# A change to a kernel

A Trainium2 kernel in raw Bass. Each change is traced through the code before it is run; then its result is given, and at the end why.

## The inputs

From the reference program:

~~~python
kernel_name = 'mk_cond_resid_d4_seqx_r2_74f21f'
~~~

The reference program's inputs, by name, type and shape:

~~~text
x: float32 [2, 2048, 512]
cond_1024: float32 [2, 512]
L0_cond_base_layer: float32 [512, 512]
L0_cond_w1: float32 [512, 512]
L0_cond_b1: float32 [512]
L0_cond_w2: float32 [512, 8192]
L0_cond_b2: float32 [8192]
L0_cond_ln_g: float32 [512]
L0_cond_ln_b: float32 [512]
L1_cond_W_ih: float32 [512, 512]
L1_cond_W_hh: float32 [512, 512]
L1_cond_b_ih: float32 [512]
L1_cond_b_hh: float32 [512]
L2_cond_Wx: float32 [512, 2048]
L2_cond_Wh: float32 [512, 2048]
L2_cond_b: float32 [2048]
L3_cond_Wx: float32 [512, 2048]
L3_cond_Wh: float32 [512, 2048]
L3_cond_b: float32 [2048]
~~~

## The kernel

This version passes the check below. Parts that the changes do not touch are left out, as marked.

~~~python
from contextlib import ExitStack
import concourse.bass as bass
from concourse import mybir
F32 = mybir.dt.float32
BF16 = mybir.dt.bfloat16
ALU = mybir.AluOpType
ACT = mybir.ActivationFunctionType
AXX = mybir.AxisListType.X
P = 128
NB = 2
T = 2048
D = 512
NJ = 4
NH = 4
C = 32
RANK = 8
NG = 4
NM = NG * NH
EPS = 1e-5
PARTS = 3
ROWS = PARTS * NB
HB = NH * NB
GB = NM * NB
DMA = 16
# ... lines 25 to 42 stand in the diff
    names = " ".join("abcd"[:len(ap.shape) - 2])
    last = f"p {names} (n two) -> p {names} n two"
    return ap.bitcast(BF16).rearrange(last, two=2)[(slice(None),) * len(ap.shape) + (1,)]
class Memory:
    def __init__(self, nc, ctx):
        self.nc, self.ctx = nc, ctx
    def sb(self, name, shape, dt=F32):
        return self.ctx.enter_context(self.nc.sbuf_tensor(name, shape, dt))
    def ps(self, name):
        return self.ctx.enter_context(self.nc.psum_tensor(name, [P, 512], F32))
    def sem(self, name):
        return self.ctx.enter_context(self.nc.semaphore(name))
# ... lines 55 to 59 left out
GATE_RUNS = ((0, 0, 2), (2, 3, 1), (3, 2, 1))
NRUN = len(GATE_RUNS)
def load_gate_rows(eng, dst, src, sem):
    for to, of, n in GATE_RUNS:
        eng.dma_start(dst[:, D * to:D * (to + n)], src[:, D * of:D * (of + n)]).then_inc(sem, DMA)
def load_gate_blocked(eng, dst, src, sem):
    for to, of, n in GATE_RUNS:
        load_blocked(eng, dst[:, :, D * to:D * (to + n)], src[:, D * of:D * (of + n)], sem)
def load_gate_bias(eng, dst, src, sem):
    for to, of, n in GATE_RUNS:
        load_bias(eng, dst[:, NH * to:NH * (to + n)], src[D * of:D * (of + n)], sem)
def condition(nc, ins, keep, xw_dram):
    ident, cond_t, layer, wih_t, hterm = keep["ident"], keep["cond_t"], keep["layer"], keep["wih_t"], keep["hterm"]
# ... lines 73 to 75 left out
    with ExitStack() as ctx:
# ... lines 77 to 98 left out
        bank = [m.ps(f"cbank{i}") for i in range(6)]
# ... lines 100 to 103 left out
        s_bias = m.sem("c_bias")
# ... lines 105 to 107 left out
        s_out = m.sem("c_out")
        s_back = m.sem("c_back")
        s_pool = m.sem("c_pool")
        s_dve = m.sem("c_dve")
        s_act = m.sem("c_act")
        s_pe = m.sem("c_pe")
# ... lines 114 to 116 left out
        with nc.Block() as block:
# ... lines 118 to 145 left out
                done(dve.tensor_copy(cond_t[:, :, :], small[:, 0:HB].rearrange("p (h b) -> p h b", h=NH)), "cond_t")
# ... lines 147 to 193 left out
            def _(pool):
                pool.memset(ident[:, :], 0.0).then_inc(s_pool, 1)
                pool.memset(hid_t[:, :, :], 0.0).then_inc(s_pool, 1)
                pool.wait_ge(s_pool, 2)
                pool.affine_select(out=ident[:, :], in_=ident[:, :], compare_op=ALU.not_equal, fill=1.0,
                                   base=0, pattern=[[-1, P]], channel_multiplier=1).then_inc(s_pool, 1)
            @block.scalar
            def _(act):
                for n in range(NPIECE):
                    if n == NW2:
                        act.wait_ge(s_dve, V["variance"])
                        act.activation(stat[:, 3:4], stat[:, 2:3], ACT.Sqrt).then_inc(s_act, 1)
                        act.wait_ge(s_pool, 3)
                        act.wait_ge(s_w1, 2 * DMA)
                        act.wait_ge(s_pe, J_HID)
                        for h in range(NH):
                            act.activation(hid_t[:, h, 0:NB], small[:, 32 + NB * h:32 + NB * h + NB], ACT.Gelu,
                                           bias=b1_t[:, h:h + 1]).then_inc(s_act, 1)
                    if n >= NW2:
                        act.wait_ge(s_pe, J_XW + 2 * (n - NW2) + 1)
                    load_blocked(act, w2[n % NW2][:, :, :], ins["w2"][:, W2N * n:W2N * n + W2N], s_w2[n % NW2])
            @block.tensor
            def _(pe):
# ... lines 217 to 244 left out
                for ho in range(NH):
                    for h in range(NH):
                        mm = pe.matmul(small[:, 64 + NB * ho:64 + NB * ho + NB], block_cols(whh_t[:, h, :], ho),
                                       cond_t[:, h, :], start=(h == 0), stop=(h == NH - 1))
                mm.then_inc(s_pe, 1)
                for k in range(2 * NPIECE):
                    n, half = divmod(k, 2)
# ... lines 252 to 255 left out
                    for h in range(NH):
                        mm = pe.matmul(bank[4 + k % 2][:, :], hid_t[:, h, :],
# ... lines 258 to 260 left out
                pe.wait_ge(s_back, DMA)
                for k in range(NB * NH):
                    b, h = divmod(k, NH)
                    if k >= 4:
# ... lines 265 to 306 stand in the diff
            @block.sync
# ... lines 308 to 331 stand in the diff
                            s, n = evacuated((job - NBANK) % JOBS)
                            pe.wait_ge(s, at(u, STEPS, n - (STEPS if job < NBANK else 0)))
                            return bank[job % NBANK]
                        pe.wait_ge(s_rows[k], v * (NB * DMA) + NB * DMA)
                        for h in range(NH):
                            to = bank_of(J_T + h)
                            for n in range(NB * TR):
                                mm = pe.transpose(to[:, P * n:P * n + P], block_cols(rows[k][:, n // TR, n % TR, :], h),
# ... lines 340 to 342 left out
                        for ho in range(NH):
                            to = bank_of(J_L0 + ho)
                            for b in range(NB):
                                for h in range(NH):
                                    mm = pe.matmul(to[:, TILE * b:TILE * b + TILE], block_cols(layer[b][:, h, :], ho),
# ... lines 348 to 350 left out
                        pe.wait_ge(s_dve, at(u, STEPS, 2 * NH))
                        for ho in range(NH):
                            to = bank_of(J_L1 + ho)
                            for h in range(NH):
# ... lines 355 to 379 stand in the diff
                            act.wait_ge(s_pe, at(u, JOBS, J_T + h + 1))
                            act.copy(x_t[:, h, :], bank[(J_T + h) % NBANK][:, :]).then_inc(s_act, 1)
                        for h in range(NH):
                            act.wait_ge(s_pe, at(u, JOBS, J_L1 + h + 1))
                            for b in range(NB):
# ... lines 385 to 406 stand in the diff
                            dve.wait_ge(s_pe, at(u, JOBS, J_L0 + h + 1))
                            dve.tensor_tensor(sum_t[:, h, :], bank[(J_L0 + h) % NBANK][:, :], x_t[:, h, :],
                                              ALU.add).then_inc(s_dve, 1)
                            dve.wait_ge(s_dve, at(u, STEPS, 2 * h + 1))
                            dve.tensor_tensor(x0_t[:, h, :], sum_t[:, h, :], x_t[:, h, :], ALU.add).then_inc(s_dve, 1)
                        dve.wait_ge(s_x1st, u * DMA + DMA)
                        for h in range(NH):
                            dve.wait_ge(s_act, at(u, STEPS, NH + 2 * h + 2))
# ... lines 415 to 430 stand in the diff
    STEPS = 1 + PARTS * NS
    def by_tile(ap, s):
        return ap.rearrange("p (m s j c) -> p s j m c", m=NMS, s=NS, j=NJ)[:, s]
# ... lines 434 to 439 stand in the diff
            if h:
                pool.wait_ge(s_cut, STEPS * h)
            if h + 1 < NH:
# ... lines 443 to 447 left out
            pool.wait_ge(s_cut, STEPS * h + 1)
            for s in range(NS):
                pool.tensor_copy(parts[:, h, 1, :, s], by_tile(upper(rest), s)).then_inc(s_cut, 1)
# ... lines 451 to 517 stand in the diff
                    dve.memset(gates[l][:, :], 0.0).then_inc(s_init, 1)
                    dve.memset(gc[l][:, :], 0.0).then_inc(s_init, 1)
                    dve.wait_ge(s_init, before + 1)
                    dve.tensor_copy(part(st, 0), cond_t[:, :, :]).then_inc(s_init, 1)
                    dve.wait_ge(s_init, before + 4)
# ... lines 523 to 590 stand in the diff
                    w = wh[l][:, :, :, :, :, :, :].rearrange("p h k j s m c -> p h k j s (m c)")
                    for h in range(NH):
                        for k in range(PARTS):
                            for s in range(NS):
                                for j in range(NJ):
                                    mm = pe.matmul(gates[l][C * j:C * j + SPAN, 0:NMS * C], placed(state[l], h, s),
                                                   w[:, h, k, j, s, :],
                                                   start=(h == 0 and k == 0 and s == 0),
# ... lines 599 to 661 stand in the diff
                            act.wait_ge(S[l]["pre_o"], n)
# ... lines 663 to 725 stand in the diff
                            ifg = 3 * NH // NS
                            dve.wait_ge(s["xp"], n)
                            dve.wait_ge(s["mm"], n)
                            dve.transpose(gates_t[l][:, :, NS * NB:],
                                          gates[l][:, 0:NMS * C].rearrange("p (m c) -> p m c", c=C)
                                          ).then_inc(s["trans"], 1)
# ... lines 732 to 737 stand in the diff
                                              ALU.mult).then_inc(s["prod"], 1)
                            dve.wait_ge(s["prod"], n)
                            dve.tensor_tensor(gc[l][:, HB:], prod[l][:, 0:HB], prod[l][:, HB:],
# ... lines 741 to 745 left out
                            dve.wait_ge(s["h"], n)
                            dve.tensor_tensor(part(st, 1), part(st, 0), upper(part(st, 0)),
                                              ALU.subtract).then_inc(s["r1"], 1)
# ... lines 749 to 768 stand in the diff
        keep = {
            "ident": m.sb("ident", [P, P]),
# ... lines 771 to 792 stand in the diff
    "W_ih": "L1_cond_W_ih", "W_hh": "L1_cond_W_hh", "b_ih": "L1_cond_b_ih", "b_hh": "L1_cond_b_hh",
    "Wx2": "L2_cond_Wx", "Wh2": "L2_cond_Wh", "b_l2": "L2_cond_b",
    "Wx3": "L3_cond_Wx", "Wh3": "L3_cond_Wh", "b_l3": "L3_cond_b",
}
def kernel(**inputs):
# ... lines 798 to 801 left out
    arrays, ins = {}, {}
    for short, name in NAMES.items():
        a = np.ascontiguousarray(inputs[name])
        arrays[f"in_{short}"] = a
        ins[short] = nc.dram_tensor(f"in_{short}", a.shape, mybir.dt.from_np(a.dtype), kind="ExternalInput").ap()
# ... lines 807 to 810 left out
~~~

## The check

Each version is built for the chip and then run in the instruction-level simulator with its race detector on. The run must end, and the outputs must be finite and agree with the reference within bounds. A version can fail by a data race, a semaphore race, a deadlock, NaN or inf, wrong values, a read of memory that it has not written, or a refusal by the build. The simulator fills memory that was never written with NaN and refuses most reads of bytes that still belong to an earlier tile. The race detector takes semaphore waits and drains, with what follows from them, as order. Queue order serves between TensorE's matmuls and transposes, except in the row-tile case below; on another engine it does not order a compute instruction's write after an earlier compute instruction's read, whatever the distance. It also counts as data races, when nothing orders them, two engines on one PSUM bank and 32-partition quadrant, reads included; two matmuls from different row tiles of one tiling mode into one bank and quadrant; and two Pool instructions in which different Q7 cores both read or both write the same 16 partitions, the cores being counted from each operand's start partition. A wait on an engine's compute instruction covers its earlier compute instructions. Most reads of SBUF or PSUM bytes last written under another tensor's name are refused, padding included.

## Change 1, to the kernel above

~~~diff
--- before.py
+++ after.py
@@ -25,18 +25,16 @@
 TILE = 256
 NTILE = T // TILE
 TCOL = NB * TILE
-HALF = NTILE // 2
-CH = 64
+CH = 16
 NCH = T // CH
-CCOL = NB * CH
-QB = 512 // CCOL
-NQ = NM // QB
+TOK = NB * CH
+QM = NM // 4
+QN = QM * C
 NS = 2
 NMS = NM // NS
 SPAN = PARTS * NS * NB
-assert QB == NH
-LATE = HALF * TILE // CH
 KEEP_WARM = 12
+assert TOK == C and CH == 4 * NH
 def block_cols(ap, h):
     return ap[:, P * h:P * h + P]
 def upper(ap):
@@ -265,42 +263,33 @@
                         pe.wait_ge(s_dve, V[f"layer{k - 4}"])
                     pe.matmul(bank[k % 4][:, :], block_cols(xab[:, b, 0:D], h), xab[:, b, D:2 * D],
                               start=True, stop=True).then_inc(s_pe, 1)
-def front(nc, ins, keep, x1_dram, xp_dram, first, project, pool_stream=None):
-    ident, layer, wih_t, hterm, bias = keep["ident"], keep["layer"], keep["wih_t"], keep["hterm"], keep["bias"][0]
+def front(nc, ins, keep, x1_dram, pool_stream, cut_done, wx2):
+    ident, layer, wih_t, hterm = keep["ident"], keep["layer"], keep["wih_t"], keep["hterm"]
     TR = TILE // P
     with ExitStack() as ctx:
         m = Memory(nc, ctx)
-        rows = [m.sb(f"rows{i}_{first}", [P, NB, TR, D]) for i in range(2)]
-        x_t = m.sb(f"x_t_{first}", [P, NH, TCOL])
-        sum_t = m.sb(f"sum_t_{first}", [P, NH, TCOL])
-        x0_t = m.sb(f"x0_t_{first}", [P, NH, TCOL])
-        tanh_t = m.sb(f"tanh_t_{first}", [P, NH, TCOL])
-        x1_t = m.sb(f"x1_t_{first}", [P, NH, NB, TILE])
-        wx = keep["wx2"]
-        if project:
-            xp = m.sb("xp_stage", [P, TILE, GB])
+        rows = [m.sb(f"rows{i}", [P, NB, TR, D]) for i in range(2)]
+        x_t = m.sb("x_t", [P, NH, TCOL])
+        x0_t = m.sb("x0_t", [P, NH, TCOL])
+        sum_t = tanh_t = m.sb("sum_t", [P, NH, TCOL])
+        x1_t = m.sb("x1_t", [P, NH, NB, TILE])
         NBANK = 4
-        bank = [m.ps(f"pbank{i}_{first}") for i in range(NBANK)]
-        s_wx = m.sem(f"p_wx_{first}")
-        s_rows = [m.sem(f"p_rows{i}_{first}") for i in range(2)]
-        s_x1st = m.sem(f"p_x1st_{first}")
-        s_xpst = m.sem(f"p_xpst_{first}")
-        s_pe = m.sem(f"p_pe_{first}")
-        s_act = m.sem(f"p_act_{first}")
-        s_dve = m.sem(f"p_dve_{first}")
-        J_T, J_L0, J_L1, J_XP = 0, NH, 2 * NH, 3 * NH
-        JOBS = 3 * NH + (NM if project else 0)
-        STEPS = 3 * NH + (NM // 2 if project else 0)
+        bank = [m.ps(f"pbank{i}") for i in range(NBANK)]
+        s_wx = m.sem("p_wx")
+        s_rows = [m.sem(f"p_rows{i}") for i in range(2)]
+        s_x1st = m.sem("p_x1st")
+        s_pe = m.sem("p_pe")
+        s_act = m.sem("p_act")
+        s_dve = m.sem("p_dve")
+        J_T, J_L0, J_L1 = 0, NH, 2 * NH
+        STEPS = JOBS = 3 * NH
         assert JOBS % NBANK == 0
         def evacuated(k):
             if k < J_L0:
                 return s_act, k + 1
             if k < J_L1:
                 return s_dve, 2 * (k - J_L0) + 1
-            if k < J_XP:
-                return s_act, NH + 2 * (k - J_L1) + 2
-            mblk = k - J_XP
-            return (s_act if mblk % 2 else s_dve), 3 * NH + mblk // 2 + 1
+            return s_act, NH + 2 * (k - J_L1) + 2
         def at(u, per_tile, n):
             return u * per_tile + (per_tile + n)
         with nc.Block() as block:
@@ -308,24 +297,22 @@
             def _(sp):
                 def load_rows(u):
                     for b in range(NB):
-                        src = ins["x"][b, bass.ds((first + u) * TILE, TILE), :].rearrange("(r p) d -> p r d", p=P)
+                        src = ins["x"][b, bass.ds(u * TILE, TILE), :].rearrange("(r p) d -> p r d", p=P)
                         sp.dma_start(rows[u % 2][:, b, :, :], src).then_inc(s_rows[u % 2], DMA)
                 load_rows(0)
-                if project:
-                    load_gate_blocked(sp, wx[:, :, :], ins["Wx2"], s_wx)
-                for u in range(1, HALF):
+                for u in range(1, NTILE):
                     if u >= 2:
                         sp.wait_ge(s_pe, at(u - 2, JOBS, J_L0))
                     load_rows(u)
-                sp.wait_ge(s_x1st, (HALF + 1) * DMA)
-                if project:
-                    sp.wait_ge(s_xpst, (HALF + 1) * DMA)
-            if pool_stream:
-                block.gpsimd(pool_stream)
+                sp.wait_ge(*cut_done)
+                load_gate_blocked(sp, wx2[:, :, :], ins["Wx2"], s_wx)
+                sp.wait_ge(s_x1st, (NTILE + 1) * DMA)
+                sp.wait_ge(s_wx, NRUN * DMA)
+            block.gpsimd(pool_stream)
             @block.tensor
             def _(pe):
                 pe.sem_inc(s_pe, JOBS)
-                with pe.Fori(0, HALF // 2) as v:
+                with pe.Fori(0, NTILE // 2) as v:
                     for k in range(2):
                         u = 2 * v + k
                         def bank_of(job):
@@ -355,25 +342,11 @@
                                 mm = pe.matmul(to[:, :], block_cols(wih_t[:, h, :], ho), x0_t[:, h, :],
                                                start=(h == 0), stop=(h == NH - 1))
                             mm.then_inc(s_pe, 1)
-                        if project:
-                            pe.wait_ge(s_dve, at(u, STEPS, 3 * NH))
-                            pe.wait_ge(s_wx, NRUN * DMA)
-                            for mblk in range(NM):
-                                g, ho = divmod(mblk, NH)
-                                to = bank_of(J_XP + mblk)
-                                for h in range(NH):
-                                    mm = pe.matmul(to[:, :], block_cols(wx[:, h, D * g:D * g + D], ho),
-                                                   x1_t[:, h, :, :].rearrange("p b t -> p (b t)"),
-                                                   start=(h == 0), stop=(h == NH - 1))
-                                mm.then_inc(s_pe, 1)
-            def xp_block(mblk):
-                return xp[:, :, NB * mblk:NB * mblk + NB].rearrange("p t b -> p b t")
             @block.scalar
             def _(act):
                 act.sem_inc(s_act, STEPS)
                 act.sem_inc(s_x1st, DMA)
-                act.sem_inc(s_xpst, DMA)
-                with act.Fori(0, HALF // 2) as v:
+                with act.Fori(0, NTILE // 2) as v:
                     for k in range(2):
                         u = 2 * v + k
                         for h in range(NH):
@@ -385,22 +358,12 @@
                                 cols = slice(TILE * b, TILE * b + TILE)
                                 act.activation(tanh_t[:, h, cols], bank[(J_L1 + h) % NBANK][:, cols], ACT.Tanh,
                                                bias=hterm[:, h, b:b + 1]).then_inc(s_act, 1)
-                        if project:
-                            act.wait_ge(s_xpst, u * DMA + DMA)
-                            for mblk in range(1, NM, 2):
-                                act.wait_ge(s_pe, at(u, JOBS, J_XP + mblk + 1))
-                                act.activation(xp_block(mblk),
-                                               bank[(J_XP + mblk) % NBANK][:, :].rearrange("p (b t) -> p b t", b=NB),
-                                               ACT.Identity, bias=bias[:, mblk:mblk + 1]).then_inc(s_act, 1)
                         act.wait_ge(s_dve, at(u, STEPS, STEPS))
-                        act.wait_ge(s_act, at(u, STEPS, STEPS))
-                        act.dma_start(x1_dram[:, :, :, bass.ds((first + u) * TILE, TILE)], x1_t[:, :, :, :]).then_inc(s_x1st, DMA)
-                        if project:
-                            act.dma_start(xp_dram[:, bass.ds((first + u) * TILE, TILE), :], xp[:, :, :]).then_inc(s_xpst, DMA)
+                        act.dma_start(x1_dram[:, :, :, bass.ds(u * TILE, TILE)], x1_t[:, :, :, :]).then_inc(s_x1st, DMA)
             @block.vector
             def _(dve):
                 dve.sem_inc(s_dve, STEPS)
-                with dve.Fori(0, HALF // 2) as v:
+                with dve.Fori(0, NTILE // 2) as v:
                     for k in range(2):
                         u = 2 * v + k
                         for h in range(NH):
@@ -415,16 +378,9 @@
                             dve.tensor_tensor(x1_t[:, h, :, :], x0_t[:, h, :].rearrange("p (b t) -> p b t", b=NB),
                                               tanh_t[:, h, :].rearrange("p (b t) -> p b t", b=NB),
                                               ALU.add).then_inc(s_dve, 1)
-                        if project:
-                            dve.wait_ge(s_xpst, u * DMA + DMA)
-                            for mblk in range(0, NM, 2):
-                                dve.wait_ge(s_pe, at(u, JOBS, J_XP + mblk + 1))
-                                dve.tensor_scalar(xp_block(mblk),
-                                                  bank[(J_XP + mblk) % NBANK][:, :].rearrange("p (b t) -> p b t", b=NB),
-                                                  bias[:, mblk:mblk + 1], None, ALU.add).then_inc(s_dve, 1)
 def recurrent_weights(m, name):
     return m.sb(name, [P, NH, PARTS, NJ, NS, NMS, C], BF16)
-def cut_weights(m, source, parts, buffers, name):
+def cut_weights(m, source, parts, buffers, name, after=None):
     *raw, rest = buffers
     s_raw = [m.sem(f"{name}_raw{i}") for i in range(2)]
     s_cut = m.sem(f"{name}_cut")
@@ -434,6 +390,8 @@
     def stream(pool):
         def load(h):
             load_gate_rows(pool, raw[h % 2], source[P * h:P * h + P, :], s_raw[h % 2])
+        if after:
+            pool.wait_ge(*after)
         load(0)
         for h in range(NH):
             w = raw[h % 2]
@@ -451,67 +409,93 @@
                 pool.tensor_tensor(parts[:, h, 2, :, s], by_tile(rest, s), by_tile(upper(rest), s),
                                    ALU.subtract).then_inc(s_cut, 1)
     return stream, (s_cut, STEPS * NH)
-def recurrence(nc, ins, keep, x1_dram, xp_dram, out):
-    ident, cond_t, (bias2, bias3) = keep["ident"], keep["cond_t"], keep["bias"]
+LAG = 2
+class Chunk:
+    def __init__(self, a, par, layers, proj2=False, proj3=False, rows=False, carry=False):
+        self.a, self.par, self.layers = a, par, layers
+        self.proj2, self.proj3, self.rows, self.carry = proj2, proj3, rows, carry
+        self.number = 2 * a + par if isinstance(a, int) else None
+        self.first3 = self.number == LAG - 1
+        self.last2 = self.number is not None and self.number + 2 >= NCH
+    def at(self, d=0):
+        return self.a * 2 + (self.par + d)
+    def slot(self, d=0):
+        return (self.par + d) % 2
+    def half(self, d=0):
+        return self.a + (self.par + d) // 2
+    def count(self, l, s):
+        return self.a * (2 * CH) + ((self.par - LAG * l) * CH + s + 1)
+    def quarters(self, d, q):
+        return self.a * 8 + (4 * (self.par + d) + q + 1)
+    def reused(self, d, q):
+        return self.number is None or self.quarters(d, q) > 2
+def recurrence(nc, ins, keep, x1_dram, out):
+    cond_t = keep["cond_t"]
     L2, L3 = 0, 1
+    PAIR = (L2, L3)
     with ExitStack() as ctx:
         m = Memory(nc, ctx)
-        wh = [keep["wh2"], recurrent_weights(m, "wh3")]
+        wh = [keep["wh2"], keep["wh3"]]
         wx = [keep["wx2"], m.sb("wx3", [P, NH, NG * D])]
-        cut3, wh3_cut = cut_weights(m, ins["Wh3"], wh[L3], [wx[L3][:, i, :] for i in range(3)], "wh3")
-        xp = keep["xp"]
-        x1, x2, x2_before, y = (keep["chunks"][:, i] for i in range(4))
-        y_rows = m.sb("y_rows", [CCOL, D])
-        gates_t = [m.sb(f"gates_t{l}", [P, NMS, NS * NB + C]) for l in (L2, L3)]
-        pre = [m.sb(f"pre{l}", [P, GB]) for l in (L2, L3)]
-        sig = [m.sb(f"sig{l}", [P, 3 * HB]) for l in (L2, L3)]
-        gc = [m.sb(f"gc{l}", [P, 2 * HB]) for l in (L2, L3)]
-        prod = [m.sb(f"prod{l}", [P, 2 * HB]) for l in (L2, L3)]
-        tanh_c = [m.sb(f"tanh_c{l}", [P, HB]) for l in (L2, L3)]
-        state = [m.sb(f"state{l}", [P, NH, SPAN + NB * (NS - 1)]) for l in (L2, L3)]
-        gates = [m.ps(f"gates{l}") for l in (L2, L3)]
-        bias_cols = m.sb("bias_cols", [P, NQ, QB * CCOL])
-        bank = [m.ps(f"rbank{i}") for i in range(NQ)]
-        rows = m.ps("rrows")
+        bias = keep["bias_all"]
+        x1p = m.sb("x1p", [P, 2, NH, NB, CH])
+        x1r = m.sb("x1r", [P, 2, NH, NB, CH])
+        x2 = m.sb("x2", [P, 2, NH, NB, CH])
+        y = m.sb("y", [P, 2, NH, NB, CH])
+        y_rows = m.sb("y_rows", [P, 2, NH * C])
+        turned = [m.sb(f"turned{l}", [P, 2, QM, TOK]) for l in PAIR]
+        xp = [m.sb(f"xp{l}", [P, 2, CH, GB]) for l in PAIR]
+        gates_t = [m.sb(f"gates_t{l}", [P, NMS, NS * NB + C]) for l in PAIR]
+        pre = [m.sb(f"pre{l}", [P, GB]) for l in PAIR]
+        sig = [m.sb(f"sig{l}", [P, 3 * HB]) for l in PAIR]
+        gc = [m.sb(f"gc{l}", [P, 2 * HB]) for l in PAIR]
+        prod = [m.sb(f"prod{l}", [P, 2 * HB]) for l in PAIR]
+        tanh_c = [m.sb(f"tanh_c{l}", [P, HB]) for l in PAIR]
+        state = [m.sb(f"state{l}", [P, NH, SPAN + NB * (NS - 1)]) for l in PAIR]
+        gates = [m.ps(f"gates{l}") for l in PAIR]
+        proj = [[m.ps(f"proj{l}_{i}") for i in range(2)] for l in PAIR]
         unused = m.ps("runused")
-        names = ("mm", "xp", "trans", "pre", "pre_o", "g", "prod", "c", "tanh", "h", "r1", "r2", "res")
-        S = [{n: m.sem(f"r{l}_{n}") for n in names} for l in (L2, L3)]
+        names = ("mm", "xp", "trans", "pre", "pre_o", "g", "prod", "c", "tanh", "h", "r1", "r2", "res",
+                 "proj", "turn", "ready")
+        S = [{n: m.sem(f"r{l}_{n}") for n in names} for l in PAIR]
         s_wx3 = m.sem("r_wx3")
         s_init = m.sem("r_init")
-        s_bias = m.sem("r_bias")
-        s_xp = m.sem("r_xp")
-        s_q = m.sem("r_q")
-        s_qd = m.sem("r_qd")
-        s_keep = m.sem("r_keep")
-        s_yt = m.sem("r_yt")
+        s_x1p = [m.sem(f"r_x1p{i}") for i in range(2)]
+        s_x1r = [m.sem(f"r_x1r{i}") for i in range(2)]
         s_yr = m.sem("r_yr")
-        s_out = m.sem("r_out")
-        s_lx1 = [m.sem(f"r_lx1_{i}") for i in range(2)]
-        s_lmm = m.sem("r_lmm")
-        s_lcopy = m.sem("r_lcopy")
-        s_lstore = m.sem("r_lstore")
-        late_x1 = (x2_before, y)
-        stage = xp[L3]
+        s_out = [m.sem(f"r_out{i}") for i in range(2)]
+        OUT = NJ * DMA
         def part(st, k):
             first = NS * NB * k + NB * (NS - 1)
             return st[:, :, first:first + NB]
         def placed(st, h, s):
             first = NB * (NS - 1 - s)
             return upper(st[:, h:h + 1, first:first + SPAN]).rearrange("p o n -> p (o n)")
-        def load_chunk(eng, c):
-            eng.dma_start(xp[L2][:, :, :], xp_dram[:, bass.ds(c * CH, CH), :]).then_inc(s_xp, DMA)
-            eng.dma_start(x1[:, :, :, :], x1_dram[:, :, :, bass.ds(c * CH, CH)]).then_inc(s_xp, DMA)
-        def load_late_x1(eng, chunk, i):
-            eng.dma_start(late_x1[i], x1_dram[:, :, :, bass.ds(chunk * CH, CH)]).then_inc(s_lx1[i], DMA)
+        def load_x1(eng, dst, slot, chunk, sem):
+            eng.dma_start(dst[:, slot], x1_dram[:, :, :, bass.ds(chunk * CH, CH)]).then_inc(sem[slot], DMA)
+        def chunks(eng, emit, end=NCH - 1):
+            emit(Chunk(0, 0, (L2,), proj2=True))
+            emit(Chunk(0, 1, (L2,), proj2=True, proj3=True))
+            emit(Chunk(1, 0, PAIR, proj2=True, proj3=True))
+            with eng.Fori(1, (end - 1) // 2) as v:
+                emit(Chunk(v, 1, PAIR, proj2=True, proj3=True, rows=True, carry=True))
+                emit(Chunk(v + 1, 0, PAIR, proj2=True, proj3=True, rows=True, carry=True))
+            for c in range(end, NCH):
+                emit(Chunk(c // 2, c % 2, PAIR, proj2=c + 1 < NCH, proj3=True, rows=True, carry=True))
+            emit(Chunk(NCH // 2, 0, (L3,), proj3=True, rows=True, carry=True))
+            emit(Chunk(NCH // 2, 1, (L3,), rows=True))
+        def last_of_quarter(s):
+            return s % NH == NH - 1
         with nc.Block() as block:
             @block.sync
             def _(sp):
-                load_chunk(sp, 0)
-                for i in range(2):
-                    load_late_x1(sp, LATE + i, i)
+                for k in range(2):
+                    load_x1(sp, x1p, k, k, s_x1p)
+                load_x1(sp, x1r, 0, 0, s_x1r)
+                load_gate_blocked(sp, wx[L3][:, :, :], ins["Wx3"], s_wx3)
             @block.vector
             def _(dve):
-                for l in (L2, L3):
+                for l in PAIR:
                     st = state[l]
                     before = 6 * l
                     dve.memset(st[:, :, :], 0.0).then_inc(s_init, 1)
@@ -523,68 +507,31 @@
                     dve.tensor_tensor(part(st, 1), part(st, 0), upper(part(st, 0)), ALU.subtract).then_inc(s_init, 1)
                     dve.wait_ge(s_init, before + 5)
                     dve.tensor_tensor(part(st, 2), part(st, 1), upper(part(st, 1)), ALU.subtract).then_inc(s_init, 1)
-            @block.gpsimd
-            def _(pool):
-                pool.memset(bias_cols[:, :, :], 0.0).then_inc(s_bias, 1)
-                pool.wait_ge(s_bias, 1)
-                for mblk in range(NM):
-                    cols = bias_cols[:, mblk // QB, CCOL * (mblk % QB):CCOL * (mblk % QB) + CCOL]
-                    pool.tensor_scalar(cols, cols, bias3[:, mblk:mblk + 1], None, ALU.add).then_inc(s_bias, 1)
-        def residual(eng, l, step):
-            src, dst = ((x1, x2), (x2_before, y))[l]
-            eng.tensor_tensor(dst[:, :, :, bass.ds(step, 1)], src[:, :, :, bass.ds(step, 1)],
-                              part(state[l], 0).rearrange("p h (b o) -> p h b o", o=1),
-                              ALU.add).then_inc(S[l]["res"], 1)
-        class Turn:
-            def __init__(self, c, layers=(), project=True, rows=True):
-                self.c, self.layers, self.project, self.rows = c, layers, project, rows
-                self.first = isinstance(c, int) and c == 0
-        def turns(eng, emit):
-            emit(Turn(0, (L2,), project=False, rows=False))
-            emit(Turn(1, (L2, L3), rows=False))
-            with eng.Fori(2, NCH) as c:
-                emit(Turn(c, (L2, L3)))
-            emit(Turn(NCH, (L3,)))
-            emit(Turn(NCH + 1, (), project=False))
-        def rounds(eng, t, body, late=None, peel=False):
-            if not t.layers:
-                return
-            if t.first:
-                def two_chunks(v, last=False):
-                    for k in range(2 * NQ):
-                        i, r = divmod(k, NQ)
-                        step = 2 * NQ * v + k
-                        body(step + 1, step)
-                        if late:
-                            late(LATE + 2 * v + i, i, r, step + 1, last)
-                loops = CH // (2 * NQ)
-                assert LATE + 2 * loops == NCH
-                with eng.Fori(0, loops - peel) as v:
-                    two_chunks(v)
-                if peel:
-                    two_chunks(loops - 1, last=True)
-                return
-            with eng.Fori(0, CH) as step:
-                body(t.c * CH + step + 1, step)
         with nc.Block() as block:
             @block.sync
             def _(sp):
-                def turn(t):
-                    if L2 in t.layers and not t.first:
-                        sp.wait_ge(S[L2]["res"], t.c * CH + 1)
-                        load_chunk(sp, t.c)
-                    if t.first:
-                        sp.wait_ge(*wh3_cut)
-                        load_gate_blocked(sp, wx[L3][:, :, :], ins["Wx3"], s_wx3)
-                        sp.wait_ge(s_lstore, (NCH - LATE) * DMA + DMA)
+                def store(d, t):
+                    sp.wait_ge(s_yr, t.at(d + 1))
+                    i = t.slot(d)
+                    for j in range(NJ):
+                        to = out[:, bass.ds(t.at(d) * CH, CH), :].rearrange("b t (h j c) -> j b t h c", j=NJ, c=C)[j]
+                        sp.dma_start(to, y_rows[C * j:C * j + C, i, :].rearrange("(b t) (h c) -> b t h c", b=NB, c=C)
+                                     ).then_inc(s_out[i], DMA)
+                def emit(t):
+                    if L2 in t.layers and t.proj2:
+                        sp.wait_ge(S[L2]["res"], t.count(L2, 0))
+                        load_x1(sp, x1r, t.slot(1), t.at(1), s_x1r)
+                        if not t.last2:
+                            sp.wait_ge(S[L2]["proj"], t.quarters(0, 3))
+                            load_x1(sp, x1p, t.slot(2), t.at(2), s_x1p)
                     if t.rows:
-                        sp.wait_ge(s_yr, t.c - 1)
-                        for b in range(NB):
-                            to = out[b, bass.ds((t.c - 2) * CH, CH), :]
-                            sp.dma_start(to, y_rows[CH * b:CH * b + CH, :]).then_inc(s_out, DMA)
-                sp.sem_inc(s_out, NB * DMA)
-                turns(sp, turn)
-                sp.wait_ge(s_out, (NCH + 1) * NB * DMA)
+                        store(-3, t)
+                for i in range(2):
+                    sp.sem_inc(s_out[i], OUT)
+                chunks(sp, emit, end=NCH - 3)
+                store(-1, Chunk(NCH // 2, 2, ()))
+                for i in range(2):
+                    sp.wait_ge(s_out[i], (NCH // 2 + 1) * OUT)
             @block.tensor
             def _(pe):
                 def matmuls(l):
@@ -599,63 +546,58 @@
                                                    stop=(h == NH - 1 and k == PARTS - 1 and s == NS - 1),
                                                    tile_position=(0, C * j), skip_group_check=True)
                     return mm
-                def turn(t):
-                    if t.project:
-                        pe.wait_ge(S[L2]["res"], t.c * CH + 1)
-                        pe.wait_ge(s_wx3, NRUN * DMA)
-                        for k in range(NQ):
-                            if k == NQ - 1 and t.rows:
-                                pe.wait_ge(S[L3]["res"], t.c * CH + 1)
-                            for mblk in range(QB * k, QB * k + QB):
-                                to = bank[k][:, CCOL * (mblk % QB):CCOL * (mblk % QB) + CCOL]
-                                for h in range(NH):
-                                    mm = pe.matmul(to, wx[L3][:, h, P * mblk:P * mblk + P],
-                                                   x2[:, h, :, :].rearrange("p b t -> p (b t)"),
-                                                   start=(h == 0), stop=(h == NH - 1))
-                            mm.then_inc(s_q, 1)
-                    if t.rows:
-                        if not t.project:
-                            pe.wait_ge(S[L3]["res"], t.c * CH + 1)
-                        for h in range(NH):
-                            mm = pe.transpose(rows[0:CCOL, P * h:P * h + P], y[:, h, :, :].rearrange("p b t -> p (b t)"),
-                                              ident[:, :])
-                        mm.then_inc(s_yt, 1)
-                    def one(n, step):
+                def project(l, t, d, q, h):
+                    i = t.slot(d)
+                    if h == 0:
+                        if q == 0 and l == L2:
+                            pe.wait_ge(s_x1p[i], (t.half(d) + 1) * DMA)
+                        if q == 0 and l == L3:
+                            pe.wait_ge(S[L2]["res"], t.at(d + 1) * CH + 1)
+                        if t.reused(d, q):
+                            pe.wait_ge(S[l]["turn"], t.quarters(d, q) - 2)
+                    tokens = (x1p if l == L2 else x2)[:, i, h, :, :].rearrange("p b t -> p (b t)")
+                    w = wx[l][:, h, :].rearrange("p (m j c) -> p j m c", j=NJ, c=C)
+                    for j in range(NJ):
+                        mm = pe.matmul(proj[l][q % 2][C * j:C * j + C, 0:QN], tokens, w[:, j, QM * q:QM * q + QM, :],
+                                       start=(h == 0), stop=(h == NH - 1),
+                                       tile_position=(0, C * j), skip_group_check=True)
+                    if h == NH - 1:
+                        mm.then_inc(S[l]["proj"], 1)
+                def keep_warm():
+                    for k in range(KEEP_WARM):
+                        for j in range(NJ):
+                            pe.matmul(unused[C * j:C * j + 24, 0:P], wh[L2][:, 0, 0, j, 0, 0, 0:24],
+                                      wh[L2][:, 0, 0, j, 0, 0:P // C, :].rearrange("p m c -> p (m c)"),
+                                      start=True, stop=True, tile_position=(0, C * j), skip_group_check=True)
+                def emit(t):
+                    for s in range(CH):
+                        q, h = divmod(s, NH)
                         for l in t.layers:
-                            pe.wait_ge(S[l]["r2"], n)
+                            pe.wait_ge(S[l]["r2"], t.count(l, s))
                             matmuls(l).then_inc(S[l]["mm"], 1)
-                        if t.layers == (L3,):
-                            for k in range(KEEP_WARM):
-                                pe.matmul(unused[:, :], wh[L2][:, 0, 0, 0, 0, 0:P // C, :].rearrange("p m c -> p (m c)"),
-                                          wh[L2][:, 0, 0, 0, :, :, :].rearrange("p s m c -> p (s m c)"),
-                                          start=True, stop=True)
-                    def late(chunk, i, r, n, last):
-                        if r == 0:
-                            pe.wait_ge(s_lx1[i], (n - 1 - NQ * i) * (DMA // (2 * NQ)) + DMA)
-                        pe.wait_ge(s_lcopy, n)
-                        for mblk in range(QB * r, QB * r + QB):
-                            to = bank[r][:, CCOL * (mblk % QB):CCOL * (mblk % QB) + CCOL]
-                            for h in range(NH):
-                                mm = pe.matmul(to, wx[L2][:, h, P * mblk:P * mblk + P],
-                                               late_x1[i][:, h, :, :].rearrange("p b t -> p (b t)"),
-                                               start=(h == 0), stop=(h == NH - 1))
-                        mm.then_inc(s_lmm, 1)
-                    rounds(pe, t, one, late)
-                    if t.first:
-                        pe.wait_ge(s_lcopy, CH + NQ)
-                        pe.wait_ge(*wh3_cut)
-                turns(pe, turn)
+                            if l == L2 and t.proj2:
+                                project(L2, t, 1, q, h)
+                            if l == t.layers[-1] and t.proj3:
+                                if t.first3 and s == 0:
+                                    pe.wait_ge(s_wx3, NRUN * DMA)
+                                project(L3, t, -1, q, h)
+                        if len(t.layers) == 1:
+                            keep_warm()
+                first = Chunk(0, 0, ())
+                for q in range(4):
+                    for h in range(NH):
+                        project(L2, first, 0, q, h)
+                chunks(pe, emit)
             @block.scalar
             def _(act):
-                def turn(t):
-                    if t.project:
-                        act.wait_ge(s_qd, t.c * (NQ))
-                    if L2 in t.layers:
-                        act.wait_ge(s_xp, t.c * (2 * DMA) + 2 * DMA)
-                    def one(n, step):
+                def emit(t):
+                    for s in range(CH):
                         for l in t.layers:
-                            act.copy(gates_t[l][:, :, 0:NS * NB], xp[l][:, bass.ds(step, 1), :].rearrange(
-                                "p o (m b) -> p (o m) b", b=NS * NB)).then_inc(S[l]["xp"], 1)
+                            if s == 0:
+                                act.wait_ge(S[l]["ready"], t.quarters(-LAG * l, 3))
+                            act.copy(gates_t[l][:, :, 0:NS * NB], xp[l][:, t.slot(), s, :].rearrange(
+                                "p (m b) -> p m b", b=NS * NB)).then_inc(S[l]["xp"], 1)
+                            n = t.count(l, s)
                             act.wait_ge(S[l]["pre"], n)
                             act.activation(sig[l][:, 0:2 * HB], pre[l][:, 0:2 * HB], ACT.Sigmoid)
                             act.activation(gc[l][:, 0:HB], pre[l][:, 2 * HB:3 * HB], ACT.Tanh).then_inc(S[l]["g"], 1)
@@ -663,63 +605,76 @@
                             act.activation(sig[l][:, 2 * HB:], pre[l][:, 3 * HB:], ACT.Sigmoid)
                             act.wait_ge(S[l]["c"], n)
                             act.activation(tanh_c[l][:, :], gc[l][:, HB:], ACT.Tanh).then_inc(S[l]["tanh"], 1)
-                    def late(chunk, i, r, n, last):
-                        act.wait_ge(s_lmm, n)
-                        if r == 0:
-                            act.wait_ge(s_lstore, (n - 1) * (DMA // NQ) + DMA)
-                        for mblk in range(QB * r, QB * r + QB):
-                            step = act.activation(stage[:, :, NB * mblk:NB * mblk + NB].rearrange("p t b -> p b t"),
-                                                  bank[r][:, CCOL * (mblk % QB):CCOL * (mblk % QB) + CCOL].rearrange(
-                                                      "p (b t) -> p b t", b=NB),
-                                                  ACT.Identity, bias=bias2[:, mblk:mblk + 1])
-                        step.then_inc(s_lcopy, 1)
-                        if r == NQ - 1:
-                            if not last:
-                                load_late_x1(act, chunk + 2, i)
-                            act.wait_ge(s_lcopy, n + NQ)
-                            act.dma_start(xp_dram[:, bass.ds(chunk * CH, CH), :], stage[:, :, :]).then_inc(s_lstore, DMA)
-                    if t.first:
-                        act.sem_inc(s_lcopy, NQ)
-                        act.sem_inc(s_lstore, DMA)
-                    rounds(act, t, one, late, peel=True)
-                act.sem_inc(S[L3]["g"], CH)
-                act.sem_inc(S[L3]["tanh"], CH)
-                turns(act, turn)
+                chunks(act, emit)
             @block.gpsimd
             def _(pool):
-                def turn(t):
-                    if t.first:
-                        cut3(pool)
-                        return
-                    def one(n, step):
-                        for l in t.layers:
-                            pool.wait_ge(S[l]["h"], n)
-                            residual(pool, l, step)
-                    rounds(pool, t, one)
+                def residual(l, t, s):
+                    i = t.slot()
+                    src, dst = (x1r, x2) if l == L2 else (x2, y)
+                    pool.wait_ge(S[l]["r2"], t.count(l, s) + 1)
+                    pool.tensor_tensor(dst[:, i, :, :, s:s + 1], src[:, i, :, :, s:s + 1],
+                                       part(state[l], 0).rearrange("p h (b o) -> p h b o", o=1),
+                                       ALU.add).then_inc(S[l]["res"], 1)
+                def add_bias(l, t, d, q):
+                    pool.wait_ge(S[l]["turn"], t.quarters(d, q))
+                    to = xp[l][:, t.slot(d), :, NB * QM * q:NB * QM * q + NB * QM]
+                    pool.tensor_tensor(to.rearrange("p t (m b) -> p m b t", b=NB),
+                                       turned[l][:, q % 2, :, :].rearrange("p m (b t) -> p m b t", b=NB),
+                                       bias[l][:, QM * q:QM * q + QM, :].rearrange("p m (b t) -> p m b t", b=NB),
+                                       ALU.add).then_inc(S[l]["ready"], 1)
+                def emit(t):
+                    if L2 in t.layers:
+                        pool.wait_ge(s_x1r[t.slot()], (t.half() + 1) * DMA)
+                    for s in range(CH):
+                        if t.carry and s == 0:
+                            add_bias(L3, t, -2, 3)
+                        if t.layers == PAIR and t.proj3 and s and s % NH == 0:
+                            add_bias(L3, t, -1, s // NH - 1)
+                        if t.proj2 and last_of_quarter(s):
+                            add_bias(L2, t, 1, s // NH)
+                        if t.layers != PAIR and t.proj3 and last_of_quarter(s):
+                            add_bias(L3, t, -1, s // NH)
+                        for l in t.layers[::-1]:
+                            residual(l, t, s)
                 pool.sem_inc(S[L2]["res"], 1)
-                pool.sem_inc(S[L3]["res"], CH + 1)
-                turns(pool, turn)
+                pool.sem_inc(S[L3]["res"], 1)
+                for q in range(4):
+                    add_bias(L2, Chunk(0, 0, ()), 0, q)
+                chunks(pool, emit)
             @block.vector
             def _(dve):
-                def turn(t):
-                    if t.project:
-                        for k in range(NQ):
-                            dve.wait_ge(s_q, (t.c - 1) * (NQ) + (k + 1))
-                            dve.tensor_tensor(xp[L3][:, :, GB // NQ * k:GB // NQ * k + GB // NQ].rearrange("p t n -> p n t"),
-                                              bank[k][:, :].rearrange("p (n t) -> p n t", t=CH),
-                                              bias_cols[:, k, :].rearrange("p (n t) -> p n t", t=CH),
-                                              ALU.add).then_inc(s_qd, 1)
-                    if t.rows:
-                        dve.wait_ge(s_yt, t.c - 1)
-                        dve.wait_ge(s_out, (t.c - 1) * (NB * DMA))
-                        dve.tensor_copy(y_rows[:, :], rows[0:CCOL, :]).then_inc(s_yr, 1)
-                    if t.project:
-                        dve.wait_ge(S[L2]["res"], t.c * CH + 1)
-                        dve.tensor_copy(x2_before[:, :, :, :], x2[:, :, :, :]).then_inc(s_keep, 1)
-                    def one(n, step):
+                def turn(l, t, d, q):
+                    n = t.quarters(d, q)
+                    dve.wait_ge(S[l]["proj"], n)
+                    if t.reused(d, q):
+                        dve.wait_ge(S[l]["ready"], n - 2)
+                    dve.transpose(turned[l][:, q % 2, :, :],
+                                  proj[l][q % 2][:, 0:QN].rearrange("p (m c) -> p m c", c=C)).then_inc(S[l]["turn"], 1)
+                def turn_rows(t, d):
+                    i = t.slot(d)
+                    dve.wait_ge(S[L3]["res"], t.at(d + 1) * CH + 1)
+                    dve.wait_ge(s_out[i], (t.half(d) + 1) * OUT)
+                    dve.transpose(y_rows[:, i, :], y[:, i, :, :, :].rearrange("p h b t -> p (h b t)")).then_inc(s_yr, 1)
+                def between(l, t, s):
+                    if l == t.layers[-1] and t.proj2 and last_of_quarter(s):
+                        turn(L2, t, 1, s // NH)
+                    if t.layers != PAIR and t.proj3 and last_of_quarter(s):
+                        turn(L3, t, -1, s // NH)
+                    if l == t.layers[0] and t.layers == PAIR:
+                        if s == 0 and t.carry:
+                            turn(L3, t, -2, 3)
+                        if s and s % NH == 0 and t.proj3:
+                            turn(L3, t, -1, s // NH - 1)
+                    if l == t.layers[0] and t.rows and s == 1:
+                        turn_rows(t, -3)
+                def emit(t):
+                    if t.layers == (L3,) and t.carry:
+                        turn(L3, t, -2, 3)
+                    for step in range(CH):
                         for l in t.layers:
                             s = S[l]
                             st = state[l]
+                            n = t.count(l, step)
                             sums = pre[l][:, :].rearrange("p (m b) -> p m b", b=NS * NB)
                             terms = gates_t[l][:, :, 0:NS * NB + SPAN].rearrange(
                                 "p m (k b) -> p m b k", b=NS * NB)[:, :, :, ::-1]
@@ -732,6 +687,7 @@
                             dve.wait_ge(s["trans"], n)
                             dve.tensor_reduce(sums[:, 0:ifg], terms[:, 0:ifg], AXX, ALU.add).then_inc(s["pre"], 1)
                             dve.tensor_reduce(sums[:, ifg:], terms[:, ifg:], AXX, ALU.add).then_inc(s["pre_o"], 1)
+                            between(l, t, step)
                             dve.wait_ge(s["res"], n)
                             dve.wait_ge(s["g"], n)
                             dve.tensor_tensor(prod[l][:, :], sig[l][:, 0:2 * HB], gc[l][:, :],
@@ -749,20 +705,14 @@
                             dve.wait_ge(s["r1"], n)
                             dve.tensor_tensor(part(st, 2), part(st, 1), upper(part(st, 1)),
                                               ALU.subtract).then_inc(s["r2"], 1)
-                            if t.first:
-                                residual(dve, l, step)
-                    rounds(dve, t, one)
-                    if t.first:
-                        dve.wait_ge(s_lstore, (NCH - LATE) * DMA + DMA)
-                for name in ("xp", "trans", "pre", "pre_o", "prod", "c", "h", "r1"):
-                    dve.sem_inc(S[L3][name], CH)
-                dve.sem_inc(S[L3]["mm"], CH)
                 dve.sem_inc(S[L2]["r2"], 1)
-                dve.sem_inc(S[L3]["r2"], CH + 1)
-                turns(dve, turn)
+                dve.sem_inc(S[L3]["r2"], 1)
+                for q in range(4):
+                    turn(L2, Chunk(0, 0, ()), 0, q)
+                chunks(dve, emit)
+                turn_rows(Chunk(NCH // 2, 2, ()), -3)
 def build(nc, ins, out):
     x1_dram = nc.dram_tensor("x1_t_all", [P, NH, NB, T], F32, kind="Internal").ap()
-    xp_dram = nc.dram_tensor("xp2_all", [P, T, GB], F32, kind="Internal").ap()
     xw_dram = nc.dram_tensor("xw_ranks", [NB, RANK, 2 * D], F32, kind="Internal").ap()
     with ExitStack() as ctx:
         m = Memory(nc, ctx)
@@ -771,22 +721,31 @@
             "cond_t": m.sb("cond_t", [P, NH, NB]),
             "hterm": m.sb("hterm", [P, NH, NB]),
             "bias": [m.sb("bias2", [P, NM]), m.sb("bias3", [P, NM])],
+            "bias_all": [m.sb(f"bias_all{l}", [P, NM, TOK]) for l in range(2)],
         }
         area = [m.sb(f"area{i}", [P, NH * D])[:, :] for i in range(3)]
         keep["layer"] = [area[b].rearrange("p (h d) -> p h d", h=NH) for b in range(NB)]
         keep["wih_t"] = area[2].rearrange("p (h d) -> p h d", h=NH)
-        keep["xp"] = [area[i].rearrange("p (t n) -> p t n", n=GB) for i in range(2)]
-        keep["chunks"] = area[2].rearrange("p (k h b t) -> p k h b t", h=NH, b=NB, t=CH)
         condition(nc, ins, keep, xw_dram)
+        keep["wh2"] = recurrent_weights(m, "wh2")
+        keep["wh3"] = recurrent_weights(m, "wh3")
         keep["wx2"] = m.sb("wx2", [P, NH, NG * D])
-        front(nc, ins, keep, x1_dram, xp_dram, 0, project=True)
-        keep["wh2"] = recurrent_weights(m, "wh2")
-        with ExitStack() as inner:
-            n = Memory(nc, inner)
-            buffers = [n.sb(f"raw{i}", [P, NG * D])[:, :] for i in range(3)]
-            cut, _ = cut_weights(n, ins["Wh2"], keep["wh2"], buffers, "wh2")
-            front(nc, ins, keep, x1_dram, xp_dram, HALF, project=False, pool_stream=cut)
-        recurrence(nc, ins, keep, x1_dram, xp_dram, out)
+        buffers = [keep["wx2"][:, i, :] for i in range(3)]
+        cut2, cut2_done = cut_weights(m, ins["Wh2"], keep["wh2"], buffers, "wh2")
+        cut3, cut3_done = cut_weights(m, ins["Wh3"], keep["wh3"], buffers, "wh3", after=cut2_done)
+        s_bias = m.sem("f_bias")
+        def pool_stream(pool):
+            for l in range(2):
+                pool.memset(keep["bias_all"][l][:, :, :], 0.0).then_inc(s_bias, 1)
+            pool.wait_ge(s_bias, 2)
+            for l in range(2):
+                for mblk in range(NM):
+                    cols = keep["bias_all"][l][:, mblk, :]
+                    pool.tensor_scalar(cols, cols, keep["bias"][l][:, mblk:mblk + 1], None, ALU.add).then_inc(s_bias, 1)
+            cut2(pool)
+            cut3(pool)
+        front(nc, ins, keep, x1_dram, pool_stream, cut3_done, keep["wx2"])
+        recurrence(nc, ins, keep, x1_dram, out)
 NAMES = {
     "x": "x", "cond": "cond_1024", "base": "L0_cond_base_layer", "w1": "L0_cond_w1", "b1": "L0_cond_b1",
     "w2": "L0_cond_w2", "b2": "L0_cond_b2", "ln_g": "L0_cond_ln_g", "ln_b": "L0_cond_ln_b",
~~~

### Trace

1. Hunks in order.
 - Constants: CH 64→16, TOK=32, QM=4, QN=128; HALF, QB, NQ, CCOL and LATE go. NCH becomes 128.
 - `front`: one pass over 8 tiles, no projection; `sum_t = tanh_t` share a buffer; pbank0-3; wx2 is loaded after `cut_done`.
 - `cut_weights`: optional `after` wait.
 - `Chunk`: index arithmetic, LAG=2.
 - `recurrence`: new x1p, x1r, x2, y, y_rows, turned and xp, two slots each; four proj banks; semaphores proj, turn, ready, s_x1p, s_x1r, s_out.
 - Bodies for sync, PE, ACT, Pool and DVE are rewritten; residuals all run on Pool.
 - `build`: bias_all, wh2, wh3 and wx2 outlive `front`; wx2 rows 0-2 serve as the raw buffers.

2. Space, bytes per partition.
 - Kept: ident 512, cond_t and hterm 64, bias 128, bias_all 4096, area 24576, wh2 and wh3 98304, wx2 32768; total 160448.
 - `front` adds rows 16384 and four buffers of 8192: 209600.
 - `recurrence` adds wx3 32768, five buffers of 1024, turned 2048, xp 8192, gates_t 2304, pre 256, sig 192, gc 128, prod 128, tanh_c 64, state 448: 212096.
 - The Trainium skill's SBUF page gives 224 KiB less 16 KiB, about 208 KiB. The sum fits by about 700 bytes, and every size is a multiple of 32.
 - PSUM: gates 2, proj 4, unused 1 make 7 of 8 banks.

3. `front`, the shared `sum_t`/`tanh_t`. Can ACT's tanh overwrite a sum still being read? PE's L1 matmuls follow `pe.wait_ge(s_dve, at(u, STEPS, 2 * NH))`, so all four x0 adds are done before ACT sees L1. Can DVE's next sum overwrite tanh still being read by its own x1 add? Sum u+1 waits for PE's L0 job, whose bank waits for ACT's x_t copy in u+1, which follows `act.wait_ge(s_dve, at(u, STEPS, STEPS))`. For u=0 that is 24: 12 initial, 8 sums and x0 adds, 4 x1 adds. Closed.

4. `front`, the counts. JOBS=STEPS=12, and ACT gives 4 copies plus 8 tanh. The x1 store for tile u makes s_x1st 16(u+2); DVE's wait of 16u+16 is for the earlier store. The last wait is 9·16=144, matching 8 stores plus 16. The wx2 load follows `sp.wait_ge(*cut_done)`, so no raw read remains, and NRUN·16 is waited before the block ends.

5. The cuts. STEPS·NH=28. cut3 waits for 28 on cut2's semaphore before loading wx2 rows again. bias_all is zeroed, waited on (s_bias 2), then added column by column on disjoint columns. Closed.

6. Chunk schedule. Default end 127: v runs 1..62, giving chunks 3..126, then 127, 128, 129. On sync, end 125: v runs 1..61, chunks 3..124, then 125..127. Both cover every chunk. L3 at chunk 2, s=0 has count 32−32+1=1; at chunk 129, s=15 it is 2048.

7. Projection. Tokens [128,32] against 4·32 columns at column tile j give partitions 32j..32j+31; DVE's 32×32 transpose puts feature 32j+c on its partition with tokens along the row. That matches xp's (m b) columns. Each proj bank holds one group per quadrant, so no `first_mm` clears another group. Reuse waits on turn n−2; for L3 at t, s=4 (q=1) that is the previous chunk's q=3, which DVE turns at t, s=0 under carry. DVE's wait for proj is met by matmuls that PE issues in or before the step DVE has reached. No cycle appears.

8. ready, turn and xp. At t, s=0, ACT needs L3 quarter 4(t−2)+4. DVE turns it in L2's `between`, before its `res` wait, and Pool adds the bias first thing at s=0. ACT's L2 work precedes that wait. Does Pool overwrite an xp slot ACT still reads? The turn it waits for follows DVE's `xp` waits of the previous chunk. Closed. The add_bias operands have three free dimensions, as do the kept `parts` operations on Pool.

9. x1 loads. x1p chunk t+2 waits for proj 4t+4, when PE has read slot t. x1r chunk t+1 waits for res 16t+1, when residuals through t−1 are done. Counts (half+1)·16 match, with one load in flight per semaphore.

10. Rows out. turn_rows at t, s=1 takes chunk t−3 and waits for L3 res (t−2)·16+1. Its y slot is next written at t+1, whose r2 comes later on DVE. y_rows waits for s_out: for chunk 0, (0+1)·64=64, the initial value. The end, Chunk(64,2) with d=−3, is chunk 127, slot 1. Closed.

11. x2 slots. L3's residual has `src = x2` at `i = t.slot()`, and L2's has `dst = x2` at the same `i`. Pool runs `for l in t.layers[::-1]: residual(l, t, s)`. At chunk 2, s=0: first L3 reads x2[:,0,:,:,0:1] (chunk 0's result), then L2 writes exactly those bytes (chunk 2's result). Reversing the layers puts the read first in issue order, so the values are right if queue order holds. Is completion ordered?

12. The only wait between them is L2's `pool.wait_ge(S[l]["r2"], t.count(l, s) + 1)`, here 32+1+1=34. That value comes from DVE's L2 step 0 of chunk 2. L3's read itself waited for L3's r2 at 2, from DVE's L3 step 0, which DVE issues after L2 step 0. So the L2 value does not depend on L3's residual. The read's completion raises S[L3]["res"] to 2; DVE waits on that in L3 step 1, after the L2 r2 of step 0. Pool never waits on S[L3]["res"], and no drain stands there.

13. Does Pool's queue serve as the order? The check says that on an engine other than TensorE it does not order a write after an earlier read. The Trainium skill's GPSIMD page likewise says that an instruction's completion gates only what waits on its semaphore and does not hold back the next Pool instruction; its stale-read case is about different cores, while here each core touches its own partitions. The check's rule decides. The pair recurs at each s of chunks 2..127.

14. Other pieces. PE's L3 projection reads of x2 slot t−1 end before PE's first L2 matmul of t+1, so Pool's write there is ordered. The state read by a residual is protected by DVE's `res` wait. keep_warm writes only `runused`.

15. Weighing: space, counts and the cross-engine waits hold, and no cycle was found. The fault is the unordered Pool read and write of x2, met at chunk 2, step 0, with no schedule that supplies a wait. The forecast is a data race; the values would otherwise probably be right.

Verdict before the run: it fails with a data race (chance of passing: 12 in 100).

### Result

The version was refused by the build.

~~~text
AssertionError: Cannot rearrange SBTensorHandle or PSumTensorHandle across different partitions
  line 531, in _: chunks(sp, emit, end=NCH - 3)
  line 481, in chunks: emit(Chunk(v, 1, PAIR, proj2=True, proj3=True, rows=True, carry=True))
  line 528, in emit: store(-3, t)
  line 518, in store: sp.dma_start(to, y_rows[C * j:C * j + C, i, :].rearrange("(b t) (h c) -> b t h c", b=NB, c=C)
~~~

## Trying a fix

The build refuses a rearrange that splits SBUF partitions. While sync is built, line 531 enters `chunks`, line 481 emits the first looped chunk, line 528 calls `store(-3, t)`, and line 518 applies "(b t) (h c) -> b t h c" to `y_rows`. The change added that line: its 32 rows at `C * j` are partitions, so b and t would be two partition dimensions. A repair must keep partitions in dim 0. In `out`, b and t do not merge; each j can take two DMAs of 16 rows, starting at `C * j + CH * b`. A slot then takes 4·2·16 = 128 per store, which `OUT` and the initial count must match. Steps 11 to 13 found a second fault: L2 overwrites x2 without L3's read complete; a wait on L3's `res` supplies that order.

~~~diff
--- before.py
+++ after.py
@@ -465,5 +465,5 @@
         s_yr = m.sem("r_yr")
         s_out = [m.sem(f"r_out{i}") for i in range(2)]
-        OUT = NJ * DMA
+        OUT = NJ * NB * DMA
         def part(st, k):
             first = NS * NB * k + NB * (NS - 1)
@@ -516,6 +516,8 @@
                     for j in range(NJ):
                         to = out[:, bass.ds(t.at(d) * CH, CH), :].rearrange("b t (h j c) -> j b t h c", j=NJ, c=C)[j]
-                        sp.dma_start(to, y_rows[C * j:C * j + C, i, :].rearrange("(b t) (h c) -> b t h c", b=NB, c=C)
-                                     ).then_inc(s_out[i], DMA)
+                        for b in range(NB):
+                            first = C * j + CH * b
+                            sp.dma_start(to[b], y_rows[first:first + CH, i, :].rearrange("p (h c) -> p h c", c=C)
+                                         ).then_inc(s_out[i], DMA)
                 def emit(t):
                     if L2 in t.layers and t.proj2:
@@ -527,6 +529,6 @@
                     if t.rows:
                         store(-3, t)
-                for i in range(2):
-                    sp.sem_inc(s_out[i], OUT)
+                for i in (0, 1) * NB:
+                    sp.sem_inc(s_out[i], NJ * DMA)
                 chunks(sp, emit, end=NCH - 3)
                 store(-1, Chunk(NCH // 2, 2, ()))
@@ -613,4 +615,6 @@
                     src, dst = (x1r, x2) if l == L2 else (x2, y)
                     pool.wait_ge(S[l]["r2"], t.count(l, s) + 1)
+                    if l == L2 and L3 in t.layers:
+                        pool.wait_ge(S[L3]["res"], t.count(L3, s) + 1)
                     pool.tensor_tensor(dst[:, i, :, :, s:s + 1], src[:, i, :, :, s:s + 1],
                                        part(state[l], 0).rearrange("p h (b o) -> p h b o", o=1),
~~~

Each store now reads 16 partitions in dim 0 against a matching [t, h, c] view of `out`. Eight DMAs give 128 per store, and each slot ends at 65·128 = 8320. The new Pool wait is for a residual that Pool has already issued, so it adds no cycle; at chunk 2, step 0 it waits for 2. The main risk is a later refusal, such as the projection's three-dimensional moving operand against a two-dimensional output, since the build stopped before PE. Chance of passing: 64 in 100.

The patched version was refused by the build.

~~~text
IndexError: For AP AP { tensor: Py(0x7f59e7c26b60), offset: Int(0), ap: BoxedI64Pairs([[1048576, 2], [512, 2048], [1, 512]]), const_val: None, runtime_checks: RuntimeChecks(None), dep_tracking_offset: None }, index DynSlice(start=2064, size=16, step=1), with start_max=2064, for dimension 1 is out of range [0, 2048). This range may be overly conservative - you can refine it with nc.s_assert_within/ge/le()
  line 752, in build: recurrence(nc, ins, keep, x1_dram, out)
  line 511, in recurrence: @block.sync
  line 534, in _: store(-1, Chunk(NCH // 2, 2, ()))
  line 517, in store: to = out[:, bass.ds(t.at(d) * CH, CH), :].rearrange("b t (h j c) -> j b t h c", j=NJ, c=C)[j]
~~~

### A second try, on top of the first

The run shows the first fault gone: every store inside `chunks` now builds, and another fault that it hid shows. Line 534 calls `store(-1, Chunk(NCH // 2, 2, ()))`, and line 517 slices `out` at `t.at(d) * CH`. With a = 64, par = 2 and d = -1, `at` gives 64·2 + 1 = 129, so the start is 129·16 = 2064, past dimension 1's range of 2048. The change wrote that call; step 10 of the trace took it as d = -3. The numbered chunks and the L3 tail store up to 129 - 3 = 126, and DVE ends with `turn_rows(Chunk(NCH // 2, 2, ()), -3)`, chunk 127. The last store must be the same chunk: d = -3 starts at 2032, uses slot 1 and waits for `s_yr` of 128, which DVE's 128 turns reach.

~~~diff
--- before.py
+++ after.py
@@ -532,5 +532,5 @@
                     sp.sem_inc(s_out[i], NJ * DMA)
                 chunks(sp, emit, end=NCH - 3)
-                store(-1, Chunk(NCH // 2, 2, ()))
+                store(-3, Chunk(NCH // 2, 2, ()))
                 for i in range(2):
                     sp.wait_ge(s_out[i], (NCH // 2 + 1) * OUT)
~~~

The last store then covers rows 2032 to 2047, and each slot receives 64 stores of 128 on top of the initial 128, matching the final wait for 8320. The index stays inside `out`, and DVE's last turn supplies the count, so the end closes. PE, Pool and DVE have not been built yet: a refusal of the projection's operand shapes, or a race that the trace missed, remains the main risk. Chance of passing: 66 in 100.

The patched version passed the check.

The check passes, so the split stores and the moved tail store are confirmed together; the patched version was not run on a chip. The patch cures both refusals and keeps the change's aims, at eight store DMAs per chunk instead of four. The Pool wait on `res` rests on the check's rule and on steps 11 to 13: no run had it removed. As step 13 notes, each core touches its own partitions in both residuals, so no fault on a chip is shown for the version without that wait.

## Why change 1 failed

The deciding rule is the one in the message: a rearrange of an SBUF or PSUM tensor may not go across partitions. It fits the Trainium skill's DMA page, by which an SBUF-side DMA pattern takes its partition from dim 0 only. The old kernel sliced `y_rows[CH * b:CH * b + CH, :]` once per batch, which left dim 0 whole. The second refusal has its own rule: a slice's largest start plus its size must stay inside the dimension. The old tail, `Turn(NCH + 1, ...)` with offset `t.c - 2`, ended at chunk NCH - 1.

On a chip. The build refuses this version, so no program exists and nothing reaches a chip.

The trace in hindsight. Step 10 went wrong. It checked slots and the value 64 for `s_out` but never tested the operand's `(b t)`, which splits a 32-partition slice.

Step 10 also misread the tail. `turn_rows` uses d=-3, but sync had -1. The second run showed the build refusing that slice; with the slice out of the way, the call's wait for `s_yr` at 130 would still have outrun DVE's 128 turns.

Steps 11 to 13 named a missing order on x2. The patched version adds a wait there; whether the failing version would have raced was not run. Step 15 ranked the race first, though a build refusal precedes any race. Its statement that the counts and cross-engine waits hold was also false, because of the tail store.

To carry over. When a change writes a `rearrange` on an SBUF or PSUM operand, of a DMA or of an engine instruction, check whether it splits the partition dimension, before counting semaphores. Where two engines share a chunk offset, evaluate it at the tail call on each engine.
